# A change to a kernel

A Trainium2 kernel in raw Bass for eight cores. Each change is traced through the code before it is run; then its result is given, and at the end why.

## The inputs

From the reference program:

~~~python
kernel_name = 'mk_sandwich_d1_jaxref_2048_e48b06'
def setup_inputs(seed: int = 0):
    np.random.seed(seed)
    _w = jnp.asarray
    def _L0_attn_setup():
        import jax, jax.numpy as jnp
        import numpy as np
        DIM = 2048
        N_HEADS = 32
        N_KV_HEADS = 8
        HEAD_DIM = DIM // N_HEADS
        ROPE_BASE = 10000.0
        BATCH = 2
        SEQ = 2048
        def _rope_cos_sin(seq_len, dtype=jnp.float32):
            inv_freq = 1.0 / ROPE_BASE ** (jnp.arange(0, HEAD_DIM, 2, dtype=jnp.float32) / HEAD_DIM)
            pos = jnp.arange(seq_len, dtype=jnp.float32)
            freqs = pos[:, None] * inv_freq[None, :]
            return (jnp.cos(freqs).astype(dtype), jnp.sin(freqs).astype(dtype))
        def _apply_rope(x, cos, sin):
            cos = cos[None, None, :, :]
            sin = sin[None, None, :, :]
            x_even = x[..., ::2]
            x_odd = x[..., 1::2]
            rot_even = x_even * cos - x_odd * sin
            rot_odd = x_even * sin + x_odd * cos
            out = jnp.stack((rot_even, rot_odd), axis=-1)
            return out.reshape(x.shape)
        key = jax.random.key(seed)
        ks = jax.random.split(key, 5)
        s = 0.02
        return {'x': jax.random.normal(ks[0], (BATCH, SEQ, DIM), dtype=jnp.float32), 'wq': jax.random.normal(ks[1], (DIM, N_HEADS * HEAD_DIM), dtype=jnp.float32) * s, 'wk': jax.random.normal(ks[2], (DIM, N_KV_HEADS * HEAD_DIM), dtype=jnp.float32) * s, 'wv': jax.random.normal(ks[3], (DIM, N_KV_HEADS * HEAD_DIM), dtype=jnp.float32) * s, 'wo': jax.random.normal(ks[4], (DIM, DIM), dtype=jnp.float32) * s}
    _L0_attn_in = _L0_attn_setup()
    def _L0_ffn_setup():
        import jax, jax.numpy as jnp
        import numpy as np
        ZERO_POINT = 128.0
        def _dequant(wq, scale):
            return (wq.astype(jnp.float32) - ZERO_POINT) * scale[:, None]
        key = jax.random.key(seed)
        ks = jax.random.split(key, 7)
        H, I = (2048, 8192)
        B, S = (2, 2048)
        hidden_state = jax.random.normal(ks[0], (B, S, H), dtype=jnp.float32)
        gate_w = jax.random.randint(ks[1], (I, H), 0, 256, dtype=jnp.int32)
        up_w = jax.random.randint(ks[2], (I, H), 0, 256, dtype=jnp.int32)
        down_w = jax.random.randint(ks[3], (H, I), 0, 256, dtype=jnp.int32)
        gate_scale = jax.random.uniform(ks[4], (I,), dtype=jnp.float32) * 0.02
        up_scale = jax.random.uniform(ks[5], (I,), dtype=jnp.float32) * 0.02
        down_scale = jax.random.uniform(ks[6], (H,), dtype=jnp.float32) * 0.02
        return {'hidden_state': hidden_state, 'gate_w': gate_w, 'gate_scale': gate_scale, 'up_w': up_w, 'up_scale': up_scale, 'down_w': down_w, 'down_scale': down_scale}
    _L0_ffn_in = _L0_ffn_setup()
    _d = {
        "L0_attn_x": _L0_attn_in["x"],
        "L0_attn_wq": _L0_attn_in["wq"],
        "L0_attn_wk": _L0_attn_in["wk"],
        "L0_attn_wv": _L0_attn_in["wv"],
        "L0_attn_wo": _L0_attn_in["wo"],
        "L0_ffn_gate_w": _L0_ffn_in["gate_w"],
        "L0_ffn_gate_scale": _L0_ffn_in["gate_scale"],
        "L0_ffn_up_w": _L0_ffn_in["up_w"],
        "L0_ffn_up_scale": _L0_ffn_in["up_scale"],
        "L0_ffn_down_w": _L0_ffn_in["down_w"],
        "L0_ffn_down_scale": _L0_ffn_in["down_scale"],
    }
    _x0 = _d["L0_attn_x"]
    _d["L0_attn_x"] = jax.random.normal(jax.random.fold_in(jax.random.key(seed), 1), (4, 2048, 2048), dtype=_x0.dtype)
    del _x0
    return _d
~~~

## The kernel

This version passes the check below.

~~~python
import ml_dtypes
import numpy as np
from collections import namedtuple
from contextlib import ExitStack
import concourse.bass as bass
import concourse.mybir as mybir
from concourse.bass_utils import run_bass_kernel_spmd
F32 = mybir.dt.float32
BF16 = mybir.dt.bfloat16
I32 = mybir.dt.int32
AX = mybir.AxisListType.X
OP = mybir.AluOpType
ACT = mybir.ActivationFunctionType
DIM = 2048
SEQ = 2048
HD = 64
EPS = 1e-5
KB = 1024
NX = 16
NP = 8
NG = 8
XS = 3
FS = 5
LAG = 3
PS = 5
QOFF = 13
NST = 32 * 9
QSTART = [0, 4, 9, 13, 18, 22, 27, 31]
TRSLOT = [29, 34, 43, 47]
TRBANK = [7, 6, 6, 7]
BOUND = 8
NIB = 64
WS = 4
DS = 8
def _bank_pieces():
    def piece(cc, ch, off):
        s = max((cc // 2) * 128 + 64 * (cc % 2), ch * 512)
        return (cc, s, (ch + 1) * 512 - s, off)
    lo = [[piece(0, 0, 0)],
          [piece(1, 0, 0), piece(7, 0, 448)],
          [piece(2, 0, 0), piece(6, 0, 384)],
          [piece(3, 0, 0), piece(5, 0, 320)],
          [piece(4, 0, 256)]]
    hi = [[piece(8, 1, 0)],
          [piece(9, 1, 0), piece(15, 1, 448)],
          [piece(10, 1, 0), piece(14, 1, 384)],
          [piece(11, 1, 0), piece(13, 1, 320)],
          [piece(12, 1, 256)]]
    full = [[piece(cc, 1, 0)] for cc in range(8)]
    return [(lo[0], lo[1]), (lo[2], lo[3]), (lo[4], full[0]),
            (full[1], hi[0]), (full[2], hi[1]), (full[3], hi[2]),
            (full[4], hi[3]), (hi[4], full[5]), (full[6], full[7])]
STEPS = _bank_pieces()
STEP_COLS = [(0, 1024), (0, 1024), (256, 1024), (0, 1024), (0, 1024), (0, 1024),
             (0, 1024), (256, 1024), (0, 1024)]
STEP_MASKS = [[(0, 512, 2), (960, 64, 1)], [(0, 512, 2), (384, 448, 2)], [(256, 64, 1)],
              [(512, 64, 1)], [(512, 448, 2)], [(512, 384, 2)], [(512, 320, 2)],
              [(256, 64, 1)], []]
MASKED_STEPS = sum(1 for m in STEP_MASKS if m)
def masks_through(i):
    h, s = divmod(i, 9)
    return h * MASKED_STEPS + sum(1 for m in STEP_MASKS[:s + 1] if m)
class Ctx:
    pass
class Chain:
    def __init__(self, e, sem):
        self.e, self.sem, self.n = e, sem, 0
    def inc(self, ins):
        ins.then_inc(self.sem, 1)
        self.n += 1
    def wait(self):
        self.e.wait_ge(self.sem, self.n)
SEMS = """const_in wv_in wo_inA wo_inB dsc_in gs_in out_st
eye_rdy ln_mv ln_rstd ln_done xt_tr xt_ev k_mm v_mm k_rd k_rot v_ev kt_tr kt_ev
kn_rdy kn_t kn_diag kn_b q_mm q_rd q2_rdy c_rdy q_rot q_tr q_ev
s_mm exp_done mask_done pv_mm den_rdy att_done
o_mm o_ev o_mv o_rstd x2_add x2_mv x2_rstd l3_done l3_tr l3_evA l3_evB
wz g_mm u_mm silu_done h_done wz_d
d_mm y_mm y_ev y_mv xr_done out_add
self_dve self_act""".split()
GROUPS = [("x_in", XS), ("wk_in", 4), ("wq_in", 2), ("xo_in", 2), ("x2_st", 2),
          ("x2_in", NP), ("w_in", WS), ("wd_in", DS)]
Sems = namedtuple("Sems", SEMS + [n for n, _ in GROUPS])
def build_nc():
    nc = bass.Bass("TRN2", target_bir_lowering=False)
    c = Ctx()
    c.nc = nc
    din = lambda name, shape, dt: nc.dram_tensor(name, list(shape), dt, kind="ExternalInput").ap()
    c.xb = din("xb", [SEQ, DIM], F32)
    c.xown = din("xown", [1024, DIM], F32)
    c.wq_p = din("wq_p", [NG, 128, 4096], F32)
    c.wk_p = din("wk_p", [4, 128, 2048], F32)
    c.wv_p = din("wv_p", [4, 128, 2048], F32)
    c.wo_p = din("wo_p", [4, 128, 8192], F32)
    c.wg_p = din("wg_p", [64, 128, 2048], I32)
    c.wu_p = din("wu_p", [64, 128, 2048], I32)
    c.wd_p = din("wd_p", [4, 16, 128, 2048], I32)
    c.gsc = din("gsc", [128, 64], F32)
    c.usc = din("usc", [128, 64], F32)
    c.dsc = din("dsc", [1, 2048], F32)
    c.qcos = din("qcos", [128, 256], F32)
    c.qsin = din("qsin", [128, 256], F32)
    c.kcos = din("kcos", [128, 512], F32)
    c.ksin = din("ksin", [128, 512], F32)
    c.mask = din("mask", [128, 64], BF16)
    c.eye = din("eye", [128, 128], F32)
    c.out = nc.dram_tensor("out", [1024, DIM], F32, kind="ExternalOutput").ap()
    c.x2scr = nc.dram_tensor("x2scr", [1024, DIM], F32).ap()
    with ExitStack() as top:
        one = lambda n: top.enter_context(nc.semaphore(n))
        c.s = Sems(*[one(n) for n in SEMS],
                   *[[one(f"{n}{k}") for k in range(m)] for n, m in GROUPS])
        sb = lambda name, shape, dt: top.enter_context(nc.sbuf_tensor(name, shape, dt))
        END = 206976
        slab = sb("slab", [128, END // 2], BF16)
        def vb(off, cols, parts=128):
            return slab[0:parts, off // 2:off // 2 + cols]
        def vf(off, cols, parts=128):
            return slab[0:parts, off // 2:off // 2 + 2 * cols].bitcast(F32)
        c.kT = vb(0, 16384, 65)
        c.v = vb(32 * KB, 12288)
        c.wk = vb(56 * KB, 8192)
        c.wv = vb(72 * KB, 8192)
        c.xown_t = vb(88 * KB, 16384)
        c.xt = [vf((120 + 8 * i) * KB, 2048) for i in range(XS)]
        c.l1 = [vb((144 + 4 * i) * KB, 2048) for i in range(2)]
        c.attT = vb(120 * KB, 16384)
        c.wq = [vb((152 + 8 * i) * KB, 4096) for i in range(2)]
        c.fm = [vb((168 + 4 * i) * KB, 2048) for i in range(FS)]
        c.qT = [vb((168 + 8 * i) * KB, 4096, 65) for i in range(2)]
        c.p = [vb((184 + 2 * i) * KB, 1024) for i in range(PS)]
        c.kcos_s = vf(188 * KB, 512)
        c.ksin_s = vf(190 * KB, 512)
        c.kt4 = [vf((194 + i) * KB, 256) for i in range(4)]
        c.rden = vf(194 * KB, 1024)
        c.ones8 = vf(184 * KB, 128, 8)
        c.kdiag = vf(184 * KB + 512, 8, 8)
        c.kc = vf(184 * KB + 544, 1, 8)
        c.krot = [vb((198 + i) * KB, 512) for i in range(2)]
        c.ksq = vb(200 * KB, 512)
        c.qrot = vb(198 * KB, 264 * NP)
        c.wo = [vb((56 + 16 * i) * KB, 8192) for i in range(4)]
        c.ap = [vf((32 + 8 * i) * KB, 2048) for i in range(2)]
        c.xo = [vf(152 * KB, 2048), vf(48 * KB, 2048)]
        c.l3 = [vb((184 + 4 * i) * KB, 2048) for i in range(2)]
        c.ln3 = vb(0, 16384)
        c.hdn = vb(32 * KB, 65536)
        c.wg = [vb((160 + 8 * i) * KB, 2048) for i in range(WS)]
        c.wu = [vb((164 + 8 * i) * KB, 2048) for i in range(WS)]
        c.gs = [vb(192 * KB + KB * i, 512) for i in range(4)]
        c.wd = [vb((160 + 4 * i) * KB, 2048) for i in range(DS)]
        c.y = vb(0, 16384)
        c.dsc_b = vf(192 * KB, 2048)
        c.x2r = [vf((32 + 8 * i) * KB, 2048) for i in range(NP)]
        c.gsc_s = vf(200 * KB, 64)
        c.usc_s = vf(200 * KB + 256, 64)
        c.ystat = vf(200 * KB + 512, 8 * 24)
        c.pview = lambda i, first, dist, n: vb((184 + 2 * i) * KB + 2 * first, n * dist).rearrange(
            "p (a r) -> p a r", a=n)[:, :, 0:64]
        c.nmr = sb("nmr", [128, 2], F32)
        c.negm = sb("negm", [128, 2], F32)
        c.qt4 = sb("qt4", [128, 512], F32)
        c.qcos_s = sb("qcos_s", [128, 256], F32)
        c.qsin_s = sb("qsin_s", [128, 256], F32)
        c.eye_f = sb("eye_f", [128, 128], F32)
        c.qsq = c.eye_f[:].bitcast(BF16)
        c.eye_b = sb("eye_b", [128, 128], BF16)
        c.mask_s = sb("mask_s", [128, 64], BF16)
        c.stat6 = sb("stat6", [128, 24], F32)
        c.mv = sb("mv", [128, 4], F32)
        c.lnt = sb("lnt", [128, 2], F32)
        c.rstd = sb("rstd", [128, 2], F32)
        c.epsv = sb("epsv", [128, 1], F32)
        c.knm = sb("knm", [128, 8], F32)
        c.kn8 = sb("kn8", [128, 8], F32)
        c.kmaxb = sb("kmaxb", [128, 8], F32)
        c.q2 = sb("q2", [128, 16], F32)
        c.cg = sb("cg", [128, 16], F32)
        c.ps = [top.enter_context(nc.psum_tensor(n, [128, 1024], F32))
                for n in ("ps01", "ps23", "ps45", "ps67")]
        c.block = top.enter_context(nc.Block())
        @c.block.sync
        def _(e):
            sp_program(c, e)
        @c.block.gpsimd
        def _(e):
            pool_program(c, e)
        @c.block.tensor
        def _(e):
            pe_program(c, e)
        @c.block.scalar
        def _(e):
            act_program(c, e)
        @c.block.vector
        def _(e):
            dve_program(c, e)
    return nc
def bank(c, i, n=1, parts=128):
    return c.ps[i // 2][0:parts, (i % 2) * 512:(i % 2 + n) * 512]
def q_bank(g, p):
    return p % 4 if g == 0 else 6 + p % 2
def tr_bank(g, pp):
    return 4 + pp % 2 if g == 0 else TRBANK[pp]
def q_slot(g, p):
    return 36 * (g - 1) - QOFF + QSTART[p]
def tr_slot(g, pp):
    return 36 * (g - 1) - QOFF + TRSLOT[pp]
def unit(ib, hf):
    return ib + 2 * hf if ib < 2 else 2 * ib + hf
UNITS = [(0, 0), (1, 0), (0, 1), (1, 1)] + [(ib, hf) for ib in range(2, NIB) for hf in range(2)]
DBANK = [0, 2, 4, 6, 1, 3, 5, 7]
DREADY = [125, 125, 126, 126, 127, 127, 128, 128]
def last_pv(h, ch):
    return h * 9 + (2 if ch == 0 else 8)
def sp_program(c, e):
    s = c.s
    e.dma_start(out=c.xt[0], in_=c.xb[0:128, :]).then_inc(s.x_in[0], 16)
    e.dma_start(out=c.eye_f[:], in_=c.eye).then_inc(s.const_in, 16)
    e.dma_start(out=c.xt[1], in_=c.xb[128:256, :]).then_inc(s.x_in[1], 16)
    e.dma_start(out=c.kcos_s, in_=c.kcos).then_inc(s.const_in, 16)
    e.dma_start(out=c.ksin_s, in_=c.ksin).then_inc(s.const_in, 16)
    e.dma_start(out=c.qcos_s[:], in_=c.qcos).then_inc(s.const_in, 16)
    e.dma_start(out=c.qsin_s[:], in_=c.qsin).then_inc(s.const_in, 16)
    e.dma_start(out=c.mask_s[:], in_=c.mask).then_inc(s.const_in, 16)
    for t in range(2, NX):
        if t >= XS:
            e.wait_ge(s.ln_done, t - XS + 1)
        e.dma_start(out=c.xt[t % XS], in_=c.xb[t * 128:(t + 1) * 128, :]).then_inc(s.x_in[t % XS], 16)
    e.wait_ge(s.q_mm, 7 * NP)
    e.dma_start(out=c.xo[0], in_=c.xown[0:128, :]).then_inc(s.xo_in[0], 16)
    e.wait_ge(s.pv_mm, NST)
    e.dma_start(out=c.xo[1], in_=c.xown[128:256, :]).then_inc(s.xo_in[1], 16)
    for p in range(NP):
        e.wait_ge(s.x2_add, p + 1)
        e.dma_start(out=c.x2scr[p * 128:(p + 1) * 128, :], in_=c.ap[p % 2]).then_inc(s.x2_st[p % 2], 16)
        if p + 2 < NP:
            e.dma_start(out=c.xo[p % 2], in_=c.xown[(p + 2) * 128:(p + 3) * 128, :]).then_inc(s.xo_in[p % 2], 16)
    e.wait_ge(s.h_done, 2 * NIB)
    e.dma_start(out=c.dsc_b, in_=c.dsc.partition_broadcast(128)).then_inc(s.dsc_in, 16)
    e.wait_ge(s.x2_st[0], 4 * 16)
    e.wait_ge(s.x2_st[1], 4 * 16)
    e.wait_ge(s.d_mm, 3 * 15 + 8)
    for p in range(NP):
        e.dma_start(out=c.x2r[p], in_=c.x2scr[p * 128:(p + 1) * 128, :]).then_inc(s.x2_in[p], 16)
    for p in range(NP):
        for hf in range(2):
            e.wait_ge(s.out_add, 2 * p + hf + 1)
            e.dma_start(out=c.out[p * 128:(p + 1) * 128, hf * 1024:(hf + 1) * 1024],
                        in_=c.x2r[p][:, hf * 1024:(hf + 1) * 1024]).then_inc(s.out_st, 16)
    e.wait_ge(s.out_st, 2 * NP * 16)
def pool_program(c, e):
    s = c.s
    for k in range(4):
        e.dma_start(out=c.wk[:, k * 2048:(k + 1) * 2048], in_=c.wk_p[k]).then_inc(s.wk_in[k], 16)
    for k in range(4):
        e.dma_start(out=c.wv[:, k * 2048:(k + 1) * 2048], in_=c.wv_p[k]).then_inc(s.wv_in, 16)
    for g in range(NG):
        if g >= 2:
            e.wait_ge(s.q_mm, (g - 1) * NP)
        e.dma_start(out=c.wq[g % 2], in_=c.wq_p[g]).then_inc(s.wq_in[g % 2], 16)
        if g == 3:
            for k in range(2):
                e.dma_start(out=c.wo[k], in_=c.wo_p[k]).then_inc(s.wo_inA, 16)
    e.wait_ge(s.q_mm, NG * NP)
    for k in range(2, 4):
        e.dma_start(out=c.wo[k], in_=c.wo_p[k]).then_inc(s.wo_inB, 16)
    e.dma_start(out=c.wg[0], in_=c.wg_p[0]).then_inc(s.w_in[0], 16)
    e.dma_start(out=c.wu[0], in_=c.wu_p[0]).then_inc(s.w_in[0], 16)
    e.wait_ge(s.s_mm, NST)
    for ib in range(1, 3):
        e.dma_start(out=c.wg[ib], in_=c.wg_p[ib]).then_inc(s.w_in[ib], 16)
        e.dma_start(out=c.wu[ib], in_=c.wu_p[ib]).then_inc(s.w_in[ib], 16)
    e.wait_ge(s.q_tr, NG * 4)
    e.dma_start(out=c.gsc_s, in_=c.gsc).then_inc(s.gs_in, 16)
    e.dma_start(out=c.usc_s, in_=c.usc).then_inc(s.gs_in, 16)
    for ib in range(3, NIB):
        if ib == 3:
            e.wait_ge(s.l3_tr, NP)
        if ib >= WS:
            e.wait_ge(s.u_mm, unit(ib - WS, 1) + 1)
        e.dma_start(out=c.wg[ib % WS], in_=c.wg_p[ib]).then_inc(s.w_in[ib % WS], 16)
        e.dma_start(out=c.wu[ib % WS], in_=c.wu_p[ib]).then_inc(s.w_in[ib % WS], 16)
    for gi in range(64):
        if gi < DS:
            e.wait_ge(s.u_mm, unit(NIB - WS + gi // 2, 1) + 1)
        elif (gi - DS) % 16 == 15:
            e.wait_ge(s.y_mm, 8 * ((gi - DS) // 16 + 1))
        else:
            e.wait_ge(s.d_mm, gi - DS + 1 - (gi - DS) // 16)
        e.dma_start(out=c.wd[gi % DS], in_=c.wd_p[gi // 16, gi % 16]).then_inc(s.wd_in[gi % DS], 16)
def pe_program(c, e):
    s = c.s
    def xt_tr(t):
        e.wait_ge(s.ln_done, t + 1)
        if t >= 1:
            e.wait_ge(s.xt_ev, t)
        for dm in range(16):
            ins = e.transpose(bank(c, 0, 2).bitcast(BF16)[:, dm * 128:(dm + 1) * 128],
                              c.l1[t % 2][:, dm * 128:(dm + 1) * 128], c.eye_b[:])
        ins.then_inc(s.xt_tr, 1)
    def k_mm(t):
        e.wait_ge(s.xt_ev, t + 1)
        if t >= 2:
            e.wait_ge(s.k_rd, t - 1)
        for dm in range(16):
            if t == 0 and dm % 4 == 0:
                e.wait_ge(s.wk_in[dm // 4], 16)
            ins = e.matmul(bank(c, 2 + t % 2), c.fm[t % FS][:, dm * 128:(dm + 1) * 128],
                           c.wk[:, dm * 512:(dm + 1) * 512], start=(dm == 0), stop=(dm == 15))
        ins.then_inc(s.k_mm, 1)
    def v_mm(t):
        if t == 0:
            e.wait_ge(s.wv_in, 64)
        if t >= 2:
            e.wait_ge(s.v_ev, t - 1)
        for dm in range(16):
            ins = e.matmul(bank(c, 4 + t % 2), c.fm[t % FS][:, dm * 128:(dm + 1) * 128],
                           c.wv[:, dm * 512:(dm + 1) * 512], start=(dm == 0), stop=(dm == 15))
        ins.then_inc(s.v_mm, 1)
    def kt_tr(t):
        e.wait_ge(s.k_rot, t + 1)
        if t >= 1:
            e.wait_ge(s.kt_ev, t)
        for h in range(8):
            ins = e.transpose(bank(c, 6, parts=64).bitcast(BF16)[:, h * 128:(h + 1) * 128],
                              c.krot[t % 2][:, h * 64:(h + 1) * 64], c.eye_b[:])
        ins.then_inc(s.kt_tr, 1)
    e.wait_ge(s.eye_rdy, 1)
    xt_tr(0)
    for t in range(4):
        xt_tr(t + 1)
        k_mm(t)
    for t in range(4):
        kt_tr(t)
        v_mm(t)
    for t in range(4, NX):
        if t + 1 < NX:
            xt_tr(t + 1)
        k_mm(t)
        if t >= 5:
            kt_tr(t - 1)
        v_mm(t)
    kt_tr(NX - 1)
    def q_mms(g, p, lo, hi):
        if lo == 0:
            e.wait_ge(s.wq_in[g % 2], 16 * (g // 2 + 1))
            if g == 0:
                e.wait_ge(s.xt_ev, NX)
                e.wait_ge(s.k_rd, NX)
                if p >= 4:
                    e.wait_ge(s.q_rd, p - 3)
            else:
                e.wait_ge(s.q_rd, g * NP + p - 1)
                if g == 1 and p == 0:
                    e.wait_ge(s.kt_ev, NX)
                if p == 7:
                    e.wait_ge(s.q_ev, g * 4 + 1)
                elif g > 1 and p in (0, 2, 3):
                    e.wait_ge(s.q_ev, (g - 1) * 4 + (2, 0, 3, 4)[p])
        for dm in range(lo, hi):
            ins = e.matmul(bank(c, q_bank(g, p))[:, 0:256],
                           c.xown_t[:, dm * 1024 + p * 128:dm * 1024 + (p + 1) * 128],
                           c.wq[g % 2][:, dm * 256:(dm + 1) * 256], start=(dm == 0), stop=(dm == 15))
        if hi == 16:
            ins.then_inc(s.q_mm, 1)
    def q_trs(g, pp):
        e.wait_ge(s.q_rot, g * 2 + pp // 2 + 1)
        if g == 0:
            e.wait_ge(s.v_ev, NX)
            if pp >= 2:
                e.wait_ge(s.q_ev, pp - 1)
        else:
            e.wait_ge(s.q_rd, min(g * NP + (6, 7, 9, 10)[pp], NG * NP))
            e.wait_ge(s.q_ev, g * 4 + pp)
        b = bank(c, tr_bank(g, pp), parts=65).bitcast(BF16)
        for pl in range(2):
            for hh in range(4):
                q0 = (2 * pp + pl) * 264 + hh * 66
                ins = e.transpose(b[:, hh * 256 + pl * 128:hh * 256 + (pl + 1) * 128],
                                  c.qrot[:, q0:q0 + 65], c.eye_b[:])
        ins.then_inc(s.q_tr, 1)
    q_mms(0, 0, 0, 16)
    e.wait_ge(s.kn_rdy, 1)
    e.matmul(bank(c, 7, parts=8)[:, 0:128], c.knm[:], c.eye_f[:], start=True, stop=True).then_inc(s.kn_t, 1)
    q_mms(0, 1, 0, 16)
    e.wait_ge(s.kn_diag, 1)
    e.matmul(bank(c, 7)[:, 0:8], c.ones8[:], c.kdiag[:], start=True, stop=True).then_inc(s.kn_b, 1)
    for p in range(2, NP):
        q_mms(0, p, 0, 16)
    q_trs(0, 0)
    q_trs(0, 1)
    def scores(i):
        h, st = divmod(i, 9)
        g = h // 4
        if st == 0:
            e.wait_ge(s.q_ev, g * 4 + 2)
        if st == 2:
            e.wait_ge(s.q_ev, g * 4 + 4)
        if i < 2:
            e.wait_ge(s.kt_ev, NX)
            e.wait_ge(s.q_rd, NP)
        else:
            e.wait_ge(s.exp_done, i - 1)
        for b in range(2):
            for cc, q0, n, off in STEPS[st][b]:
                ins = e.matmul(bank(c, 2 * (i % 2) + b)[:, off:off + n],
                               c.kT[:, g * 2048 + cc * 128:g * 2048 + (cc + 1) * 128],
                               c.qT[g % 2][:, (h % 4) * 1024 + q0:(h % 4) * 1024 + q0 + n],
                               start=True, stop=True, skip_group_check=True)
        ins.then_inc(s.s_mm, 1)
    def values(i):
        h, st = divmod(i, 9)
        g = h // 4
        e.wait_ge(s.exp_done, i + 1)
        if STEP_MASKS[st]:
            e.wait_ge(s.mask_done, masks_through(i))
        if i == 0:
            e.wait_ge(s.v_ev, NX)
        for b in range(2):
            for cc, q0, n, off in STEPS[st][b]:
                ch = q0 // 512
                if cc == 0 and h >= 1:
                    e.wait_ge(s.att_done, 2 * (h - 1) + ch + 1)
                vcol = cc * 768 + (g // 2) * 192 + (g % 2) * 64
                ins = e.matmul(bank(c, 4 + ch)[:, q0 - ch * 512:q0 - ch * 512 + n],
                               c.v[:, vcol:vcol + 128],
                               c.p[i % PS][:, b * 512 + off:b * 512 + off + n],
                               start=(cc == 0), stop=(cc == (4 if ch == 0 else 7)),
                               skip_group_check=True)
        ins.then_inc(s.pv_mm, 1)
    for i in range(-QOFF, NST + LAG):
        if 0 <= i < NST:
            scores(i)
        if i == -QOFF + 6:
            q_trs(0, 2)
            q_trs(0, 3)
        if i >= LAG:
            values(i - LAG)
        for g in range(1, NG):
            for pp in range(4):
                if i == tr_slot(g, pp):
                    q_trs(g, pp)
            for p in range(NP):
                k = i - q_slot(g, p)
                if 0 <= k < 4:
                    q_mms(g, p, 4 * k, 4 * k + 4)
    def l3_tr(p):
        e.wait_ge(s.l3_done, p + 1)
        if p == 0:
            e.wait_ge(s.q_ev, NG * 4)
        else:
            e.wait_ge(s.l3_evA, p)
            e.wait_ge(s.l3_evB, p)
        for dm in range(16):
            ins = e.transpose(bank(c, 6, 2).bitcast(BF16)[:, dm * 128:(dm + 1) * 128],
                              c.l3[p % 2][:, dm * 128:(dm + 1) * 128], c.eye_b[:])
        ins.then_inc(s.l3_tr, 1)
    def o_mm(p, j, dm):
        return e.matmul(bank(c, (p * 4 + j) % 6), c.attT[:, dm * 1024 + p * 128:dm * 1024 + (p + 1) * 128],
                        c.wo[j][:, dm * 512:(dm + 1) * 512], start=(dm == 0), stop=(dm == 15),
                        skip_group_check=True)
    e.wait_ge(s.wo_inA, 32)
    e.wait_ge(s.wo_inB, 32)
    e.wait_ge(s.exp_done, NST)
    e.wait_ge(s.att_done, 60)
    for j in range(4):
        for dm in range(15):
            o_mm(0, j, dm)
    e.wait_ge(s.att_done, 64)
    for j in range(4):
        o_mm(0, j, 15).then_inc(s.o_mm, 1)
    for p in range(1, NP):
        for j in range(4):
            if p * 4 + j >= 6:
                e.wait_ge(s.o_ev, p * 4 + j - 5)
            for dm in range(16):
                ins = o_mm(p, j, dm)
            ins.then_inc(s.o_mm, 1)
        l3_tr(p - 1)
    def gate_mm(ib, hf):
        e.wait_ge(s.wz, 2 * ib + 1)
        if ib >= 2:
            e.wait_ge(s.silu_done, unit(ib - 2, hf) + 1)
        for dm in range(16):
            ins = e.matmul(bank(c, hf * 4 + ib % 2), c.wg[ib % WS][:, dm * 128:(dm + 1) * 128],
                           c.ln3[:, dm * 1024 + hf * 512:dm * 1024 + (hf + 1) * 512],
                           start=(dm == 0), stop=(dm == 15))
        ins.then_inc(s.g_mm, 1)
    def up_mm(ib, hf):
        e.wait_ge(s.wz, 2 * ib + 2)
        if ib >= 2:
            e.wait_ge(s.h_done, unit(ib - 2, hf) + 1)
        for dm in range(16):
            ins = e.matmul(bank(c, hf * 4 + 2 + ib % 2), c.wu[ib % WS][:, dm * 128:(dm + 1) * 128],
                           c.ln3[:, dm * 1024 + hf * 512:dm * 1024 + (hf + 1) * 512],
                           start=(dm == 0), stop=(dm == 15))
        ins.then_inc(s.u_mm, 1)
    e.wait_ge(s.l3_evA, 4)
    e.wait_ge(s.l3_evB, 4)
    e.wait_ge(s.o_ev, 31)
    gate_mm(0, 0)
    up_mm(0, 0)
    e.wait_ge(s.o_ev, 32)
    gate_mm(1, 0)
    l3_tr(NP - 1)
    up_mm(1, 0)
    e.wait_ge(s.l3_evA, NP)
    e.wait_ge(s.l3_evB, NP)
    for ib, hf in UNITS[2:]:
        gate_mm(ib, hf)
        up_mm(ib, hf)
    def d_mm(hq, tt, ic):
        return e.matmul(bank(c, DBANK[tt]), c.hdn[:, ic * 1024 + tt * 128:ic * 1024 + (tt + 1) * 128],
                        c.wd[(hq * 16 + ic // 4) % DS][:, (ic % 4) * 512:(ic % 4 + 1) * 512],
                        start=(ic == 0), stop=(ic == 63), skip_group_check=True)
    for hq in range(4):
        e.wait_ge(s.wz_d, hq * 16 + 1)
        for tt in range(8):
            if hq == 0:
                e.wait_ge(s.h_done, DREADY[tt])
            else:
                e.wait_ge(s.y_ev, (hq - 1) * 8 + tt + 1)
            for ic in range(4):
                ins = d_mm(hq, tt, ic)
        ins.then_inc(s.d_mm, 1)
        for icg in range(1, 15 if hq < 3 else 8):
            e.wait_ge(s.wz_d, hq * 16 + icg + 1)
            for ic in range(4 * icg, 4 * icg + 4):
                for tt in range(8):
                    ins = d_mm(hq, tt, ic)
            ins.then_inc(s.d_mm, 1)
        if hq < 3:
            e.wait_ge(s.wz_d, hq * 16 + 16)
            for tt in range(8):
                for ic in range(60, 64):
                    ins = d_mm(hq, tt, ic)
                ins.then_inc(s.y_mm, 1)
        else:
            e.wait_ge(s.wz_d, 64)
            for tt in range(8):
                for ic in range(32, 64):
                    ins = d_mm(hq, tt, ic)
                ins.then_inc(s.y_mm, 1)
def _preload_set(c, e, funcs):
    from concourse.hw_specs import get_activation_tables
    for idx, fns in enumerate(get_activation_tables(c.nc.m.arch).values()):
        if all(f in fns for f in funcs):
            return e.add_instruction(mybir.InstLoadActFuncSet(
                name=c.nc.get_next_instruction_name(),
                act_func_set_id=idx, ins=[], outs=[]))
    raise ValueError(f"no activation set contains {funcs}")
def act_program(c, e):
    s = c.s
    own = Chain(e, s.self_act)
    def inv_sqrt(k):
        own.inc(e.activation(out=c.lnt[:, k:k + 1], in_=c.mv[:, 2 * k + 1:2 * k + 2], func=ACT.Ln,
                             bias=c.epsv[:, 0:1], scale=1.0))
        own.wait()
        return e.activation(out=c.rstd[:, k:k + 1], in_=c.lnt[:, k:k + 1], func=ACT.Exp,
                            bias=0.0, scale=-0.5)
    _preload_set(c, e, [ACT.Exp, ACT.Ln])
    def rstd(t):
        e.wait_ge(s.ln_mv, t + 1)
        inv_sqrt(t % 2).then_inc(s.ln_rstd, 1)
    def xt_ev(t):
        e.wait_ge(s.xt_tr, t + 1)
        if t >= FS:
            e.wait_ge(s.v_mm, t - FS + 1)
        src = bank(c, 0, 2).bitcast(BF16)
        e.copy(out=c.fm[t % FS][:], in_=src)
        e.copy(out=c.xown_t.rearrange("p (d o) -> p d o", d=16)[:, :, t * 64:(t + 1) * 64],
               in_=src.rearrange("p (d o) -> p d o", d=16)[:, :, 0:64]).then_inc(s.xt_ev, 1)
    def v_ev(t):
        e.wait_ge(s.v_mm, t + 1)
        dst = c.v[:, t * 768:(t + 1) * 768].rearrange("p (j r) -> p j r", j=4)
        src = bank(c, 4 + t % 2).rearrange("p (j r) -> p j r", j=4)
        e.copy(out=dst[:, :, 0:64], in_=src[:, :, 0:64])
        e.copy(out=dst[:, :, 128:192], in_=src[:, :, 64:128]).then_inc(s.v_ev, 1)
    def kt_ev(t):
        e.wait_ge(s.kt_tr, t + 1)
        e.copy(out=c.kT.rearrange("p (h k) -> p h k", h=8)[0:64, :, t * 128:(t + 1) * 128],
               in_=bank(c, 6, parts=64).bitcast(BF16).rearrange("p (h k) -> p h k", h=8)).then_inc(s.kt_ev, 1)
    e.wait_ge(s.eye_rdy, 1)
    rstd(0)
    for t in range(5):
        rstd(t + 1)
        xt_ev(t)
    for t in range(4):
        kt_ev(t)
        v_ev(t)
    for t in range(4, NX):
        if t + 2 < NX:
            rstd(t + 2)
        if t + 1 < NX:
            xt_ev(t + 1)
        if t >= 5:
            kt_ev(t - 1)
        v_ev(t)
    kt_ev(NX - 1)
    def bound(g, hf):
        e.wait_ge(s.q2_rdy, g * 2 + hf + 1)
        own.inc(e.activation(out=c.cg[:], in_=c.cg[:], func=ACT.Ln, bias=c.epsv[:, 0:1], scale=1.0))
        own.wait()
        e.activation(out=c.cg[:], in_=c.cg[:], func=ACT.Exp, bias=0.0, scale=0.5).then_inc(s.c_rdy, 1)
    def exps(i):
        c0, c1 = STEP_COLS[i % 9]
        e.wait_ge(s.s_mm, i + 1)
        if i >= PS:
            e.wait_ge(s.pv_mm, i - PS + 1)
        e.activation(out=c.p[i % PS][:, c0:c1], in_=bank(c, 2 * (i % 2), 2)[:, c0:c1], func=ACT.Exp,
                     bias=0.0, scale=1.0).then_inc(s.exp_done, 1)
    def inv_den(h, ch):
        odd = (h // 4) % 2
        nr, dr = odd * 64, (1 - odd) * 64
        den = bank(c, 4 + ch)[dr:dr + 64, :]
        e.wait_ge(s.pv_mm, last_pv(h, ch) + 1)
        own.inc(e.activation(out=den, in_=den, func=ACT.Ln, bias=0.0, scale=1.0))
        own.wait()
        if h >= 1:
            e.wait_ge(s.att_done, 2 * (h - 1) + ch + 1)
        e.activation(out=c.rden[nr:nr + 64, ch * 512:(ch + 1) * 512], in_=den, func=ACT.Exp,
                     bias=0.0, scale=-1.0).then_inc(s.den_rdy, 1)
    bound(0, 0)
    bound(0, 1)
    for i in range(-QOFF, NST + LAG):
        for g in range(1, NG):
            for hf in range(2):
                if i == q_slot(g, 4 * hf + 3) + BOUND:
                    bound(g, hf)
        if 0 <= i < NST:
            exps(i)
        for ch in range(2):
            h, st = divmod(i - LAG, 9)
            if i >= LAG and st == (2, 8)[ch]:
                inv_den(h, ch)
    def l3_ev(p):
        e.wait_ge(s.l3_tr, p + 1)
        e.copy(out=c.ln3.rearrange("p (d o) -> p d o", d=16)[:, 0:8, p * 128:(p + 1) * 128],
               in_=bank(c, 6).bitcast(BF16).rearrange("p (d o) -> p d o", d=8)).then_inc(s.l3_evA, 1)
    for p in range(NP):
        for j in range(4):
            e.wait_ge(s.o_mm, p * 4 + j + 1)
            if p >= 2 and j == 0:
                e.wait_ge(s.x2_st[p % 2], 16 * (p // 2))
            e.copy(out=c.ap[p % 2][:, j * 512:(j + 1) * 512], in_=bank(c, (p * 4 + j) % 6)).then_inc(s.o_ev, 1)
        e.wait_ge(s.o_mv, p + 1)
        inv_sqrt(0).then_inc(s.o_rstd, 1)
        if p >= 1:
            l3_ev(p - 1)
        e.wait_ge(s.x2_mv, p + 1)
        inv_sqrt(1).then_inc(s.x2_rstd, 1)
    _preload_set(c, e, [ACT.Silu])
    for u, (ib, hf) in enumerate(UNITS):
        if u == 0:
            e.wait_ge(s.gs_in, 32)
        e.wait_ge(s.g_mm, u + 1)
        if u >= 4:
            e.wait_ge(s.h_done, u - 3)
        e.activation(out=c.gs[u % 4][:], in_=bank(c, hf * 4 + ib % 2), func=ACT.Silu, bias=0.0,
                     scale=c.gsc_s[:, ib:ib + 1]).then_inc(s.silu_done, 1)
        if u == 0:
            l3_ev(NP - 1)
    _preload_set(c, e, [ACT.Exp, ACT.Ln])
    for tt in range(NP):
        k = tt % 2
        e.wait_ge(s.y_mv, tt + 1)
        own.inc(inv_sqrt(k))
        own.wait()
        own.inc(e.activation(out=c.nmr[:, k:k + 1], in_=c.negm[:, k:k + 1], func=ACT.Identity,
                             bias=0.0, scale=c.rstd[:, k:k + 1]))
        e.wait_ge(s.x2_in[tt], 16)
        own.wait()
        for hf in range(2):
            half = c.x2r[tt][:, hf * 1024:(hf + 1) * 1024]
            e.activation(out=half, in_=half, func=ACT.Identity, bias=c.nmr[:, k:k + 1],
                         scale=1.0).then_inc(s.xr_done, 1)
def dve_program(c, e):
    s = c.s
    own = Chain(e, s.self_dve)
    e.memset(c.epsv[:], EPS)
    e.memset(c.knm[:], 0.0)
    e.memset(c.kT[64:65, :], 1.0)
    e.memset(c.v.rearrange("p (a r) -> p a r", r=192)[:, :, 64:128], 1.0)
    e.wait_ge(s.const_in, 96)
    e.tensor_copy(out=c.eye_b[:], in_=c.eye_f[:]).then_inc(s.eye_rdy, 1)
    def stats(t):
        e.wait_ge(s.x_in[t % XS], 16 * (t // XS + 1))
        if t >= 1:
            e.wait_ge(s.ln_mv, t)
        for q in range(4):
            ins = e.bn_stats(out=c.stat6[:, q * 6:(q + 1) * 6], in_=c.xt[t % XS][:, q * 512:(q + 1) * 512])
        own.inc(ins)
        own.wait()
        e.bn_aggr(out=c.mv[:, 2 * (t % 2):2 * (t % 2) + 2], in_=c.stat6[:]).then_inc(s.ln_mv, 1)
    def norm(t):
        k = t % 2
        e.wait_ge(s.ln_rstd, t + 1)
        if t >= 2:
            e.wait_ge(s.xt_tr, t - 1)
        e.tensor_scalar(out=c.l1[k][:], in0=c.xt[t % XS][:], scalar1=c.mv[:, 2 * k:2 * k + 1],
                        scalar2=c.rstd[:, k:k + 1], op0=OP.subtract, op1=OP.mult).then_inc(s.ln_done, 1)
    def rope(src, nh, cos, sin, tmp, dst, rd):
        sv = src.rearrange("p (h j two) -> p h j two", h=nh, two=2)
        cb = cos[:, None, :].broadcast_to((128, nh, 32))
        sb = sin[:, None, :].broadcast_to((128, nh, 32))
        own.wait()
        e.tensor_tensor(out=tmp[0], in0=sv[:, :, :, 0], in1=cb, op=OP.mult)
        e.tensor_tensor(out=tmp[1], in0=sv[:, :, :, 1], in1=sb, op=OP.mult)
        e.tensor_tensor(out=tmp[2], in0=sv[:, :, :, 0], in1=sb, op=OP.mult)
        e.tensor_tensor(out=tmp[3], in0=sv[:, :, :, 1], in1=cb, op=OP.mult).then_inc(rd[0], 1)
        e.wait_ge(rd[0], rd[1])
        e.tensor_tensor(out=dst[:, :, 0:32], in0=tmp[0], in1=tmp[1], op=OP.subtract)
        return e.tensor_tensor(out=dst[:, :, 32:64], in0=tmp[2], in1=tmp[3], op=OP.add)
    def k_rope(t):
        e.wait_ge(s.k_mm, t + 1)
        if t >= 2:
            e.wait_ge(s.kt_tr, t - 1)
        dst = c.krot[t % 2].rearrange("p (h r) -> p h r", h=8)
        rope(bank(c, 2 + t % 2), 8, c.kcos_s[:, t * 32:(t + 1) * 32], c.ksin_s[:, t * 32:(t + 1) * 32],
             [x.rearrange("p (h j) -> p h j", h=8) for x in c.kt4], dst, (s.k_rd, t + 1)).then_inc(s.k_rot, 1)
        e.wait_ge(s.k_rot, t + 1)
        own.inc(e.tensor_tensor(out=c.ksq[:], in0=c.krot[t % 2][:], in1=c.krot[t % 2][:], op=OP.mult))
        own.wait()
        own.inc(e.reduce_sum(out=c.kn8[:], in_=c.ksq.rearrange("p (h r) -> p h r", h=8), axis=AX))
        own.wait()
        ins = e.tensor_tensor(out=c.knm[:], in0=c.knm[:], in1=c.kn8[:], op=OP.max)
        if t < NX - 1:
            own.inc(ins)
        else:
            ins.then_inc(s.kn_rdy, 1)
    stats(0)
    for t in range(NX):
        if t + 1 < NX:
            stats(t + 1)
        norm(t)
        if t >= 2:
            k_rope(t - 2)
    k_rope(NX - 2)
    k_rope(NX - 1)
    def q_rope(g, p):
        e.wait_ge(s.q_mm, g * NP + p + 1)
        if g >= 1:
            e.wait_ge(s.q_tr, (g - 1) * 4 + p // 2 + 1)
        dst = c.qrot[:, p * 264:(p + 1) * 264].rearrange("p (h r) -> p h r", h=4)[:, :, 0:64]
        own.inc(rope(bank(c, q_bank(g, p))[:, 0:256], 4, c.qcos_s[:, p * 32:(p + 1) * 32],
                     c.qsin_s[:, p * 32:(p + 1) * 32],
                     [c.qt4[:, 128 * k:128 * (k + 1)].rearrange("p (h j) -> p h j", h=4) for k in range(4)],
                     dst, (s.q_rd, g * NP + p + 1)))
        own.wait()
        sq = c.qsq.rearrange("p (h r) -> p h r", h=4)
        own.inc(e.tensor_tensor(out=sq, in0=dst, in1=dst, op=OP.mult))
        own.wait()
        own.inc(e.reduce_sum(out=c.q2[:, (p % 4) * 4:(p % 4) * 4 + 4], in_=sq, axis=AX))
        if p % 4 == 3:
            own.wait()
            if g * 2 + p // 4 >= 1:
                e.wait_ge(s.q_rot, g * 2 + p // 4)
            e.tensor_scalar(out=c.cg[:], in0=c.q2[:], scalar1=c.kmaxb[:, g:g + 1], scalar2=None,
                            op0=OP.mult).then_inc(s.q2_rdy, 1)
    def q_bound(g, hf):
        e.wait_ge(s.c_rdy, g * 2 + hf + 1)
        dst = c.qrot[:, hf * 1056:(hf + 1) * 1056].rearrange("p (a r) -> p a r", r=66)[:, :, 64]
        e.tensor_scalar(out=dst, in0=c.cg[:], scalar1=-1.0, scalar2=None, op0=OP.mult).then_inc(s.q_rot, 1)
    def q_ev(g, pp):
        e.wait_ge(s.q_tr, g * 4 + pp + 1)
        if g >= 2:
            e.wait_ge(s.s_mm, 36 * (g - 1))
        e.tensor_copy(out=c.qT[g % 2].rearrange("p (h q) -> p h q", h=4)[:, :, pp * 256:(pp + 1) * 256],
                      in_=bank(c, tr_bank(g, pp), parts=65).bitcast(BF16).rearrange("p (h q) -> p h q", h=4)
                      ).then_inc(s.q_ev, 1)
    e.memset(c.ones8[:], 1.0)
    e.wait_ge(s.kn_t, 1)
    own.inc(e.reduce_max(out=c.kc[:], in_=bank(c, 7, parts=8)[:, 0:128], axis=AX))
    own.wait()
    e.tensor_scalar(out=c.kdiag[:], in0=c.eye_f[0:8, 0:8], scalar1=c.kc[:, 0:1], scalar2=None,
                    op0=OP.mult).then_inc(s.kn_diag, 1)
    q_rope(0, 0)
    e.wait_ge(s.kn_b, 1)
    own.inc(e.tensor_copy(out=c.kmaxb[:], in_=bank(c, 7)[:, 0:8]))
    for p in range(1, 5):
        q_rope(0, p)
    q_bound(0, 0)
    for p in range(5, NP):
        q_rope(0, p)
    q_bound(0, 1)
    q_ev(0, 0)
    q_ev(0, 1)
    def masks(i):
        st = i % 9
        if not STEP_MASKS[st]:
            return
        e.wait_ge(s.exp_done, i + 1)
        for first, dist, n in STEP_MASKS[st]:
            view = c.pview(i % PS, first, dist, n)
            ins = e.tensor_tensor(out=view, in0=view,
                                  in1=c.mask_s[:, None, :].broadcast_to((128, n, 64)), op=OP.mult)
        ins.then_inc(s.mask_done, 1)
    def att(h, ch):
        nr = ((h // 4) % 2) * 64
        r0 = (h % 2) * 64
        e.wait_ge(s.den_rdy, 2 * h + ch + 1)
        e.tensor_tensor(out=c.attT[r0:r0 + 64, (h // 2) * 1024 + ch * 512:(h // 2) * 1024 + (ch + 1) * 512],
                        in0=bank(c, 4 + ch)[nr:nr + 64, :], in1=c.rden[nr:nr + 64, ch * 512:(ch + 1) * 512],
                        op=OP.mult).then_inc(s.att_done, 1)
    for i in range(-QOFF, NST + LAG + 1):
        if 1 <= i <= NST:
            masks(i - 1)
        for ch in range(2):
            h, st = divmod(i - 1 - LAG, 9)
            if i - 1 >= LAG and st == (2, 8)[ch]:
                att(h, ch)
        if i == -QOFF + 7:
            q_ev(0, 2)
            q_ev(0, 3)
        for g in range(1, NG):
            for pp in range(4):
                if i == tr_slot(g, pp) + 1:
                    q_ev(g, pp)
            for hf in range(2):
                if i == q_slot(g, 4 * hf + 3) + BOUND + 1:
                    q_bound(g, hf)
            for p in range(NP):
                if i == q_slot(g, p) + 4:
                    q_rope(g, p)
    def aggr(k):
        own.wait()
        return e.bn_aggr(out=c.mv[:, 2 * k:2 * k + 2], in_=c.stat6[:])
    def l3_ev(p):
        e.wait_ge(s.l3_tr, p + 1)
        e.tensor_copy(out=c.ln3.rearrange("p (d o) -> p d o", d=16)[:, 8:16, p * 128:(p + 1) * 128],
                      in_=bank(c, 7).bitcast(BF16).rearrange("p (d o) -> p d o", d=8)).then_inc(s.l3_evB, 1)
    def zero_point(w):
        return e.tensor_scalar(out=w[:], in0=w[:], scalar1=-128.0, scalar2=None, op0=OP.add)
    def wz(ib):
        e.wait_ge(s.w_in[ib % WS], 32 * (ib // WS + 1))
        zero_point(c.wg[ib % WS]).then_inc(s.wz, 1)
        zero_point(c.wu[ib % WS]).then_inc(s.wz, 1)
    for p in range(NP):
        a = c.ap[p % 2]
        for j in range(4):
            e.wait_ge(s.o_ev, p * 4 + j + 1)
            ins = e.bn_stats(out=c.stat6[:, j * 6:(j + 1) * 6], in_=a[:, j * 512:(j + 1) * 512])
        own.inc(ins)
        aggr(0).then_inc(s.o_mv, 1)
        if p >= 1:
            l3_ev(p - 1)
        e.wait_ge(s.o_rstd, p + 1)
        own.inc(e.tensor_scalar(out=a[:], in0=a[:], scalar1=c.mv[:, 0:1], scalar2=c.rstd[:, 0:1],
                                op0=OP.subtract, op1=OP.mult))
        e.wait_ge(s.xo_in[p % 2], 16 * (p // 2 + 1))
        own.wait()
        e.tensor_tensor(out=a[:], in0=a[:], in1=c.xo[p % 2][:], op=OP.add).then_inc(s.x2_add, 1)
        e.wait_ge(s.x2_add, p + 1)
        for j in range(4):
            ins = e.bn_stats(out=c.stat6[:, j * 6:(j + 1) * 6], in_=a[:, j * 512:(j + 1) * 512])
        own.inc(ins)
        aggr(1).then_inc(s.x2_mv, 1)
        e.wait_ge(s.x2_rstd, p + 1)
        if p >= 2:
            e.wait_ge(s.l3_tr, p - 1)
        e.tensor_scalar(out=c.l3[p % 2][:], in0=a[:], scalar1=c.mv[:, 2:3], scalar2=c.rstd[:, 1:2],
                        op0=OP.subtract, op1=OP.mult).then_inc(s.l3_done, 1)
        if 4 <= p < 7:
            wz(p - 4)
    def wzd(gi):
        e.wait_ge(s.wd_in[gi % DS], 16 * (gi // DS + 1))
        zero_point(c.wd[gi % DS]).then_inc(s.wz_d, 1)
    for u, (ib, hf) in enumerate(UNITS):
        if hf == 0 and 2 <= ib < NIB - 1:
            wz(ib + 1)
        if (ib, hf) == (NIB - 1, 0):
            for gi in range(4):
                wzd(gi)
        if (ib, hf) == (NIB - 1, 1):
            wzd(4)
            wzd(5)
        if u == 0:
            e.wait_ge(s.gs_in, 32)
            e.wait_ge(s.x2_st[0], 64)
            e.wait_ge(s.x2_st[1], 64)
        e.wait_ge(s.silu_done, u + 1)
        e.wait_ge(s.u_mm, u + 1)
        e.scalar_tensor_tensor(out=c.hdn[:, ib * 1024 + hf * 512:ib * 1024 + (hf + 1) * 512],
                               in0=bank(c, hf * 4 + 2 + ib % 2), scalar=c.usc_s[:, ib:ib + 1],
                               in1=c.gs[u % 4][:], op0=OP.mult, op1=OP.mult).then_inc(s.h_done, 1)
        if u == 0:
            l3_ev(NP - 1)
    def y_ev(hq, tt):
        e.wait_ge(s.y_mm, hq * 8 + tt + 1)
        e.tensor_tensor(out=c.y[:, tt * 2048 + hq * 512:tt * 2048 + (hq + 1) * 512], in0=bank(c, DBANK[tt]),
                        in1=c.dsc_b[:, hq * 512:(hq + 1) * 512], op=OP.mult).then_inc(s.y_ev, 1)
    def y_stats(hq, tt):
        return e.bn_stats(out=c.ystat[:, tt * 24 + hq * 6:tt * 24 + hq * 6 + 6],
                          in_=c.y[:, tt * 2048 + hq * 512:tt * 2048 + (hq + 1) * 512])
    def y_out(tt):
        for hf in range(2):
            half = c.x2r[tt][:, hf * 1024:(hf + 1) * 1024]
            e.wait_ge(s.xr_done, 2 * tt + hf + 1)
            e.scalar_tensor_tensor(out=half, in0=c.y[:, tt * 2048 + hf * 1024:tt * 2048 + (hf + 1) * 1024],
                                   scalar=c.rstd[:, tt % 2:tt % 2 + 1], in1=half,
                                   op0=OP.mult, op1=OP.add).then_inc(s.out_add, 1)
    ahead = 6
    e.wait_ge(s.dsc_in, 16)
    for hq in range(3):
        for gi in range(ahead, min(64, hq * 16 + 20)):
            wzd(gi)
        ahead = hq * 16 + 20
        for tt in range(8):
            y_ev(hq, tt)
        e.wait_ge(s.y_ev, hq * 8 + 8)
        for tt in range(8):
            own.inc(y_stats(hq, tt))
    for gi in range(ahead, 64):
        wzd(gi)
    for tt in range(NP):
        k = tt % 2
        y_ev(3, tt)
        e.wait_ge(s.y_ev, 25 + tt)
        own.inc(y_stats(3, tt))
        own.wait()
        own.inc(e.bn_aggr(out=c.mv[:, 2 * k:2 * k + 2], in_=c.ystat[:, tt * 24:(tt + 1) * 24]))
        own.wait()
        e.tensor_scalar(out=c.negm[:, k:k + 1], in0=c.mv[:, 2 * k:2 * k + 1], scalar1=-1.0, scalar2=None,
                        op0=OP.mult).then_inc(s.y_mv, 1)
        if tt >= 1:
            y_out(tt - 1)
    y_out(NP - 1)
def make_in_maps(x, wq, wk, wv, wo, gw, gscale, uw, uscale, dw, dscale):
    common = {}
    common["wq_p"] = np.ascontiguousarray(
        wq.reshape(16, 128, 8, 256).transpose(2, 1, 0, 3).reshape(8, 128, 4096))
    common["wk_p"] = np.ascontiguousarray(
        wk.reshape(4, 4, 128, 512).transpose(0, 2, 1, 3).reshape(4, 128, 2048))
    common["wv_p"] = np.ascontiguousarray(
        wv.reshape(4, 4, 128, 512).transpose(0, 2, 1, 3).reshape(4, 128, 2048))
    common["wo_p"] = np.ascontiguousarray(
        wo.reshape(16, 128, 4, 512).transpose(2, 1, 0, 3).reshape(4, 128, 8192))
    wgT = np.ascontiguousarray(gw.T)
    wuT = np.ascontiguousarray(uw.T)
    common["wg_p"] = np.ascontiguousarray(
        wgT.reshape(16, 128, 64, 128).transpose(2, 1, 0, 3).reshape(64, 128, 2048))
    common["wu_p"] = np.ascontiguousarray(
        wuT.reshape(16, 128, 64, 128).transpose(2, 1, 0, 3).reshape(64, 128, 2048))
    wdT = np.ascontiguousarray(dw.T)
    common["wd_p"] = np.ascontiguousarray(
        wdT.reshape(16, 4, 128, 4, 512).transpose(3, 0, 2, 1, 4).reshape(4, 16, 128, 2048))
    common["gsc"] = np.ascontiguousarray(gscale.reshape(64, 128).T)
    common["usc"] = np.ascontiguousarray(uscale.reshape(64, 128).T)
    common["dsc"] = np.ascontiguousarray(dscale.reshape(1, 2048))
    common["eye"] = np.eye(128, dtype=np.float32)
    inv = (1.0 / (10000.0 ** (np.arange(0, HD, 2, dtype=np.float32) / np.float32(HD)))).astype(np.float32)
    pos = np.arange(SEQ, dtype=np.float32)
    fr = pos[:, None] * inv[None, :]
    cosf = np.cos(fr).astype(np.float32)
    sinf = np.sin(fr).astype(np.float32)
    rr = np.arange(128)
    in_maps = []
    for core in range(8):
        b, delta = core // 2, core % 2
        m = dict(common)
        perm = np.where(rr < 64, rr + 64, rr - 64) if delta else rr.copy()
        gperm = (np.arange(16)[:, None] * 128 + perm[None, :]).ravel()
        m["xb"] = np.ascontiguousarray(x[b][gperm])
        ownrows = (np.arange(16)[:, None] * 128 + delta * 64 + np.arange(64)[None, :]).ravel()
        m["xown"] = np.ascontiguousarray(x[b][ownrows])
        pp = np.arange(8)[None, :]
        posq = (2 * pp + (rr[:, None] >= 64)) * 128 + delta * 64 + (rr[:, None] % 64)
        m["qcos"] = np.ascontiguousarray((cosf[posq] / 8.0).astype(np.float32).reshape(128, 256))
        m["qsin"] = np.ascontiguousarray((sinf[posq] / 8.0).astype(np.float32).reshape(128, 256))
        post = np.arange(16)[None, :] * 128 + perm[:, None]
        m["kcos"] = np.ascontiguousarray(cosf[post].astype(np.float32).reshape(128, 512))
        m["ksin"] = np.ascontiguousarray(sinf[post].astype(np.float32).reshape(128, 512))
        qrel = delta * 64 + np.arange(64)
        mask = (perm[:, None] <= qrel[None, :]).astype(np.float32)
        m["mask"] = mask.astype(ml_dtypes.bfloat16)
        in_maps.append(m)
    return in_maps
def kernel(L0_attn_x, L0_attn_wq, L0_attn_wk, L0_attn_wv, L0_attn_wo,
           L0_ffn_gate_w, L0_ffn_gate_scale, L0_ffn_up_w, L0_ffn_up_scale,
           L0_ffn_down_w, L0_ffn_down_scale):
    x = np.asarray(L0_attn_x, dtype=np.float32)
    in_maps = make_in_maps(x,
                           np.asarray(L0_attn_wq, np.float32),
                           np.asarray(L0_attn_wk, np.float32),
                           np.asarray(L0_attn_wv, np.float32),
                           np.asarray(L0_attn_wo, np.float32),
                           np.asarray(L0_ffn_gate_w, np.int32),
                           np.asarray(L0_ffn_gate_scale, np.float32),
                           np.asarray(L0_ffn_up_w, np.int32),
                           np.asarray(L0_ffn_up_scale, np.float32),
                           np.asarray(L0_ffn_down_w, np.int32),
                           np.asarray(L0_ffn_down_scale, np.float32))
    nc = build_nc()
    res = run_bass_kernel_spmd(nc, in_maps, core_ids=list(range(8)))
    out = np.empty((4, SEQ, DIM), dtype=np.float32)
    for core in range(8):
        b, delta = core // 2, core % 2
        ownrows = (np.arange(16)[:, None] * 128 + delta * 64 + np.arange(64)[None, :]).ravel()
        out[b][ownrows] = res.results[core]["out"]
    return out
~~~

## The check

Each version is built for the chip and then run in the instruction-level simulator with its race detector on. The run must end, and the outputs must be finite and agree with the reference within bounds. A version can fail by a data race, a semaphore race, a deadlock, NaN or inf, wrong values, a read of memory that it has not written, or a refusal by the build. The simulator fills memory that was never written with NaN and refuses most reads of bytes that still belong to an earlier tile.

## Change 1, to the kernel above

~~~diff
--- before.py
+++ after.py
@@ -254,18 +254,39 @@
         e.dma_start(out=c.wk[:, k * 2048:(k + 1) * 2048], in_=c.wk_p[k]).then_inc(s.wk_in[k], 16)
     for k in range(4):
         e.dma_start(out=c.wv[:, k * 2048:(k + 1) * 2048], in_=c.wv_p[k]).then_inc(s.wv_in, 16)
-    for g in range(NG):
+    def wq_load(g):
         if g >= 2:
             e.wait_ge(s.q_mm, (g - 1) * NP)
         e.dma_start(out=c.wq[g % 2], in_=c.wq_p[g]).then_inc(s.wq_in[g % 2], 16)
         if g == 3:
             for k in range(2):
                 e.dma_start(out=c.wo[k], in_=c.wo_p[k]).then_inc(s.wo_inA, 16)
-    e.wait_ge(s.q_mm, NG * NP)
-    for k in range(2, 4):
-        e.dma_start(out=c.wo[k], in_=c.wo_p[k]).then_inc(s.wo_inB, 16)
-    e.dma_start(out=c.wg[0], in_=c.wg_p[0]).then_inc(s.w_in[0], 16)
-    e.dma_start(out=c.wu[0], in_=c.wu_p[0]).then_inc(s.w_in[0], 16)
+    def wo_load():
+        e.wait_ge(s.q_mm, NG * NP)
+        for k in range(2, 4):
+            e.dma_start(out=c.wo[k], in_=c.wo_p[k]).then_inc(s.wo_inB, 16)
+        e.dma_start(out=c.wg[0], in_=c.wg_p[0]).then_inc(s.w_in[0], 16)
+        e.dma_start(out=c.wu[0], in_=c.wu_p[0]).then_inc(s.w_in[0], 16)
+    def masks(i):
+        st = i % 9
+        if not STEP_MASKS[st]:
+            return
+        e.wait_ge(s.exp_done, i + 1)
+        for first, dist, n in STEP_MASKS[st]:
+            view = c.pview(i % PS, first, dist, n)
+            ins = e.tensor_tensor(out=view, in0=view,
+                                  in1=c.mask_s[:, None, :].broadcast_to((128, n, 64)), op=OP.mult)
+        ins.then_inc(s.mask_done, 1)
+    wq_load(0)
+    wq_load(1)
+    e.wait_ge(s.const_in, 96)
+    for i in range(NST):
+        masks(i)
+        for g in range(2, NG):
+            if i == q_slot(g - 1, NP - 1) + 6:
+                wq_load(g)
+        if i == q_slot(NG - 1, NP - 1) + 6:
+            wo_load()
     e.wait_ge(s.s_mm, NST)
     for ib in range(1, 3):
         e.dma_start(out=c.wg[ib], in_=c.wg_p[ib]).then_inc(s.w_in[ib], 16)
@@ -785,16 +806,6 @@
     q_bound(0, 1)
     q_ev(0, 0)
     q_ev(0, 1)
-    def masks(i):
-        st = i % 9
-        if not STEP_MASKS[st]:
-            return
-        e.wait_ge(s.exp_done, i + 1)
-        for first, dist, n in STEP_MASKS[st]:
-            view = c.pview(i % PS, first, dist, n)
-            ins = e.tensor_tensor(out=view, in0=view,
-                                  in1=c.mask_s[:, None, :].broadcast_to((128, n, 64)), op=OP.mult)
-        ins.then_inc(s.mask_done, 1)
     def att(h, ch):
         nr = ((h // 4) % 2) * 64
         r0 = (h % 2) * 64
@@ -803,8 +814,6 @@
                         in0=bank(c, 4 + ch)[nr:nr + 64, :], in1=c.rden[nr:nr + 64, ch * 512:(ch + 1) * 512],
                         op=OP.mult).then_inc(s.att_done, 1)
     for i in range(-QOFF, NST + LAG + 1):
-        if 1 <= i <= NST:
-            masks(i - 1)
         for ch in range(2):
             h, st = divmod(i - 1 - LAG, 9)
             if i - 1 >= LAG and st == (2, 8)[ch]:
~~~

### Trace

1. Hunks in the diff's order.
   - Pool program: `for g in range(NG)` becomes `def wq_load(g)`. It touches `wq`, `wq_in`, `q_mm`, and at g==3 `wo[0..1]` and `wo_inA`.
   - Pool program: the block after it becomes `def wo_load()`, which touches `wo[2..3]`, `wo_inB`, `wg[0]`, `wu[0]` and `w_in[0]`.
   - Pool program: `masks(i)` now runs on the Pool engine (`p`, `mask_s`, `exp_done`, `mask_done`). It is driven by `for i in range(NST)`, which also places `wq_load(2..7)` and `wo_load()`. New: `e.wait_ge(s.const_in, 96)`.
   - Vector program: `def masks` is removed.
   - Vector program: the call `masks(i - 1)` is removed, with its wait on `exp_done`.

2. Is the moved multiply legal on Pool? Its operands are `c.pview(...)` and `c.mask_s`, both bf16 in SBUF, 128 partitions, with a [128, n, 64] pattern. The Trainium skill (GPSIMD Engine Reference) says this engine has no PSUM access and runs `tensor_tensor`; no operand here is in PSUM. Output and in0 are the same view, partition for partition. Each of the eight cores owns 16 partitions, so no cross-core read exists. The operands are legal.

3. Is `mask_s` loaded before Pool reads it? The transfers on `const_in` are eye, kcos, ksin, qcos, qsin and mask: 6 × 16 = 96. Pool waits for 96, the full sum, so all six have landed.

4. Are the bytes of `p` ordered?
   - `masks(i)` waits `exp_done >= i + 1`, so ACT has written `p[i % 5]`.
   - `values(i)` waits `mask_done >= masks_through(i)`. Pool increments once per masked step: eight of nine steps have masks, since `STEP_MASKS[8]` is empty. For i=8 the count is 8, for i=9 it is 9, and Pool gives the same.
   - ACT's reuse waits `pv_mm >= i - PS + 1`, and that pv follows the mask.
   - Within step 1 the two views cover columns 0–63 and 512–575, then 384–447 and 832–895. They are disjoint, so no read-after-write exists between the instructions on Pool. A core finishes its share of the first before its share of the second, so the increment on the last instruction covers both.

5. Which orders did the removed wait give the vector engine? The later vector writes are as follows.
   - `att` waits `den_rdy`, which comes after `pv_mm`.
   - `q_ev` waits `q_tr`, and from g=2 on `s_mm`.
   - `q_bound` waits `c_rdy`.
   - `q_rope` waits `q_mm` and `q_tr`.
   
   Each of these names its own producer, and none writes `p`. No vector access in this phase is left resting on `exp_done`.

6. When is each wq load issued now? `q_slot(g, p) = 36 * (g - 1) - QOFF + QSTART[p]`, with QOFF = 13 and QSTART[7] = 31. For g=2 the condition is `i == q_slot(1, 7) + 6`. `q_slot(1, 7)` = 0 − 13 + 31 = 18, so the load falls at i = 24. For g=3 it is 54 + 6 = 60, for g=7 it is 198 + 6 = 204. `wo_load` falls at `q_slot(7, 7) + 6` = 216 − 13 + 31 + 6 = 240.

7. When does TensorE need those loads? `q_mms(g, p, 4 * k, 4 * k + 4)` runs when `k = i - q_slot(g, p)` is 0 to 3. `q_slot(2, 0)` = 36 − 13 + 0 = 23. At i = 23, k = 0 and lo = 0, so TensorE executes `e.wait_ge(s.wq_in[g % 2], 16 * (g // 2 + 1))`, that is `wq_in[0] >= 32`. Before the load for g=2, `wq_in[0]` has only the 16 of `wq_load(0)`; `wq_load(1)` goes to `wq_in[1]`. So TensorE needs load 2 in its iteration 23, and Pool places it in its iteration 24.

8. Can Pool nevertheless get to its iteration 24 load while TensorE is held at 23? In the Pool loop, `masks(i)` stands ahead of the `wq_load` test.
   - 24 mod 9 = 6, and `STEP_MASKS[6]` is `[(512, 320, 2)]`, not empty. So `masks(24)` does not return early; it executes `e.wait_ge(s.exp_done, 25)`.
   - ACT's `exps(24)` gives the 25th increment and first waits `s_mm >= 25`.
   - The 25th `s_mm` comes from `scores(24)`, which TensorE issues at the top of its iteration 24.
   - TensorE's stream is sequential, and it is held at the wait of step 7 in iteration 23, after `scores(23)` and `values(20)`.
   
   The circle is: TensorE waits for `wq_in[0]`, Pool waits for `exp_done`, ACT waits for `s_mm`, and `s_mm` waits for TensorE.

9. Could another path raise `wq_in[0]` to 32? The only increments of `wq_in` are in `wq_load`. The calls are `wq_load(0)`, `wq_load(1)` and those in the loop at 24, 60, 96, 132, 168 and 204. Nothing before i = 24 adds to `wq_in[0]`. In the earlier code Pool issued the g=2 load as soon as `q_mm >= 8`, with no mask wait ahead of it. That is why TensorE's wait at 23 was met there.

10. Is TensorE really able to reach iteration 23, or does something fail before it? Load 1 is issued up front, so group 1 has its weights: its `q_slot(1, 0)` is −13, and `wq_in[1] >= 16` is met. `values(20)` at i = 23 needs `masks_through(20)`: h=2, st=2, 16 + 3 = 19. Pool's masks up to 20 depend on `exp_done` 21, which depends on `scores(20)`, issued three iterations earlier. The vector engine's `q_rope`, `q_bound` and `att` work up to there needs nothing from Pool. The run thus proceeds until the circle of step 8.

11. The rest, briefly. The same offset recurs for every g: the load is at 36(g−2)+24, the need at 36(g−1)−13 = 36(g−2)+23, always one later. Each of those load steps has i mod 9 = 6, also masked. `wo_load` at 240 waits `q_mm >= 64`; group 7's p=7 ends at 237, so that one would be sound. Its data lands in the old wk/wv region and the `wg[0]` region, with the same waits as before.

12. Weighing. The mask move itself is ordered and legal by steps 2 to 5. The placement of `wq_load(2)` behind `masks(24)` closes a cycle through TensorE's `wq_in[0] >= 32` at iteration 23. It rests on program order alone and on no timing, so every schedule meets it, and no earlier race or bad value was found. The forecast is that the run stops in a deadlock, with TensorE, Pool and ACT, and the vector engine behind them, all waiting.

Verdict before the run: it deadlocks (chance of passing: 3 in 100).

### Result

The version deadlocked.

~~~text
DeadlockException: Deadlock detected!
simulate(): machine quiescent with 5 timeline(s) still parked — deadlock:
  Core 0: PL waits for ACT, ACT waits for PE, PE waits for PL.
  Core 0: PL is stuck at I-216 (EventSemaphore, just before kernel.py:277): exp_done (Sem132) is 24 and must be >= 25. ACT I-13879 (Activation, kernel.py:631) would add 1, but comes 2 instructions after I-13877, where ACT is stuck; 263 more instructions would add to it.
  Core 0: ACT is stuck at I-13877 (EventSemaphore, just before kernel.py:631): s_mm (Sem131) is 24 and must be >= 25. PE I-2669 (Matmult, kernel.py:427) would add 1, but comes 10 instructions after I-2659, where PE is stuck; 263 more instructions would add to it.
  Core 0: PE is stuck at I-2659 (EventSemaphore, just before kernel.py:382): wq_in0 (Sem169) is 16 and must be >= 32. PL I-219 (DMACopy, kernel.py:260) would add 16, but comes 3 instructions after I-216, where PL is stuck; 2 more instructions would add to it.
  Core 0: SP is stuck at I-81 (EventSemaphore, just before kernel.py:230): q_mm (Sem124) is 16 and must be >= 56. PE I-2701 (Matmult, kernel.py:382) would add 1, but comes 42 instructions after I-2659, where PE is stuck; 47 more instructions would add to it.
  Core 0: DVE is stuck at I-16326 (EventSemaphore, just before kernel.py:784): c_rdy (Sem127) is 3 and must be >= 4. ACT I-13886 (Activation, kernel.py:625) would add 1, but comes 9 instructions after I-13877, where ACT is stuck; 12 more instructions would add to it.
~~~

## Trying a fix

Steps 7 and 8 found it: PL at exp_done 24 of 25 is `masks(24)`, ACT at s_mm 24 awaits `scores(24)`, PE at wq_in0 16 of 32 awaits `wq_load(2)`. Each load must precede its need, so index it by group g - 2, which frees its buffer.

~~~diff
--- before.py
+++ after.py
@@ -284,5 +284,5 @@
         masks(i)
         for g in range(2, NG):
-            if i == q_slot(g - 1, NP - 1) + 6:
+            if i == max(0, q_slot(g - 2, NP - 1) + 6):
                 wq_load(g)
         if i == q_slot(NG - 1, NP - 1) + 6:
~~~

Loads 2 to 7 move to i = 0, 24, 60, 96, 132 and 168, against needs at 23, 59, 95, 131, 167 and 203. Their waits on `q_mm` are met at or before 21, 57, 93, 129 and 165, load 2's before `scores(0)`, so no new circle forms. `wo[0]` and `wo[1]` still follow `q_mm >= 16`. The remaining risk is a race of the masks on Pool that the deadlock hid; steps 2 to 5 speak against it. Chance of passing: 93 in 100.

The patched version passed the check.

The run confirms that the new issue points leave no cycle and that the masks moved to Pool come through the simulator and its race detector clean; the patched version was not run on a chip. The patch cures the fault and keeps the move. It gives up a little prefetch: load 2 stands behind `masks(0)`, and load 3 behind `masks(24)` though TensorE issues group 1's last matmul at 21. `wo_load()` at 240 needs no mend.

## Why change 1 failed

The rule comes from the code: each engine runs its stream in program order, and a wait holds everything behind it, so a load must not stand behind a wait that its own consumer can feed only after it has that load. Load 3 of the patched version does stand behind `masks(24)`, which TensorE feeds at 24, and that is sound, since TensorE needs the load only at 59. In the passing kernel no mask wait stood ahead of the loads on Pool; `q_mm >= 8` alone released load 2.

A chip would hang too: the cycle is in semaphore waits and program order, and the Trainium skill's page on debugging hangs lists unsatisfiable waits as a cause.

The trace in hindsight. The forecast was right, and steps 7 and 8 decided it.

Step 10 is false in "needs nothing from Pool": `att` waits `den_rdy`, which follows `pv_mm`, which in `values` follows `mask_done`, raised on Pool alone; `q_rope` needs `q_mm`, fed by Pool's `wq` loads. Those counts are met up to iteration 23.

Step 11 is false in "Its data lands in the old wk/wv region": `wo_load` fills `wo[2]` and `wo[3]` at 88 and 104 KB, the bytes of `xown_t`; `wo[0]` and `wo[1]` take `wk` and `wv`.

The patched version's pass shows the moved masks build and run clean in the simulator.

To carry over. When a load is moved behind another task's waits on an in-order queue, compute the iteration that issues it and the iteration that first needs it, and check that no wait ahead of the load depends on the consumer getting past that need.
